# A change to a kernel

A Trainium2 kernel in raw Bass. Each change is traced through the code before it is run; then its result is given, and at the end why.

## The inputs

From the reference program:

~~~python
kernel_name = 'mk_gnn_ffn_d2_gnn_r8_8fb75c'
~~~

The reference program's inputs, by name, type and shape:

~~~text
x: float32 [1250, 512]
src: int32 [20000]
dst: int32 [20000]
edge_weight: float32 [20000]
L0_gnn_eps: float32 []
L0_gnn_W1: float32 [512, 1024]
L0_gnn_b1: float32 [1024]
L0_gnn_g1: float32 [1024]
L0_gnn_be1: float32 [1024]
L0_gnn_W2: float32 [1024, 512]
L0_gnn_b2: float32 [512]
L0_gnn_g2: float32 [512]
L0_gnn_be2: float32 [512]
L0_ffn_gate_w: float32 [1, 512, 8]
L0_ffn_experts: float32 [8, 512, 512]
L1_gnn_weight: float32 [512, 512]
L1_ffn_rw: float32 [7, 512]
L1_ffn_rb: float32 [7]
L1_ffn_w1: float32 [8, 512, 2048]
L1_ffn_b1: float32 [8, 2048]
L1_ffn_w2: float32 [8, 2048, 512]
L1_ffn_b2: float32 [8, 512]
~~~

## The kernel

This version passes the check below. Parts that the changes do not touch are left out, as marked.

~~~python
from contextlib import ExitStack
import numpy as np
import concourse.bass as bass
from concourse import mybir
F32 = mybir.dt.float32
F32R = mybir.dt.float32r
F16 = mybir.dt.float16
BF16 = mybir.dt.bfloat16
I32 = mybir.dt.int32
ACT = mybir.ActivationFunctionType
ALU = mybir.AluOpType
X = mybir.AxisListType.X
N = 1250
D = 512
TR = 125
NT = N // TR
# ... lines 17 to 21 left out
WIN = 32
NW = -(-N // WIN)
NC = NT * 128
ND = NW * WIN
# ... lines 26 to 32 left out
PLACES = 160
NP = NE * PLACES
CH = PLACES // 2
NG = NP // 128
# ... lines 37 to 41 left out
BLOCKS = [(0, 418), (418, 834), (834, 1250)]
BW = 418
# ... lines 44 to 87 left out
X_AT = 9728
REG = X_AT + NT * D * 4
A1_END = REG + NT * ND * 4
XN_AT = REG + 6 * NT * ND + 2 * NT * D * 4 + 2 * KD * N * 4 + 4096
A0_BYTES = NT * ND * 2
# ... lines 93 to 96 left out
class Room:
    def __init__(self, nc, start):
        self.nc, self.next = nc, start
    def __call__(self, name, shape, dtype):
        width = {F32: 4, F32R: 4, I32: 4, F16: 2, BF16: 2}[dtype]
        start = -(-self.nc.sbuf_base // 32) * 32
        buffer = self.nc.alloc_sbuf_tensor_at(name, shape, dtype, offset=start + self.next)
        self.next += -(-int(np.prod(shape[1:])) * width // 32) * 32
        return buffer
class Steps:
    def __init__(self, semaphore):
        self.engine, self.semaphore, self.n = None, semaphore, 0
    def on(self, engine):
        self.engine = engine
# ... lines 111 to 115 left out
    def wait(self, n=None):
# ... lines 117 to 126 left out
def phase_edges(nc, sem, g):
    room = Room(nc, g.scratch_at)
# ... lines 129 to 257 left out
def phase_adjacency(nc, sem, g):
    room = Room(nc, g.scratch_at)
    S = room("src_onehot", [EB, SLOTS, NC], BF16)
# ... lines 261 to 276 left out
    x_copied = sem("a_x_copied")
# ... lines 278 to 284 left out
    with nc.Block() as block:
# ... lines 286 to 379 left out
        def _(q):
            q.sem_inc(parts_free, 2)
            for w in range(NW):
# ... lines 383 to 388 left out
                q.tensor_tensor(g.A1T[:, :, w * WIN:(w + 1) * WIN], T[:, :, :], WP[:, par, :, 2, :],
# ... lines 390 to 436 left out
def phase_gnn0(nc, sem, g):
# ... lines 438 to 442 left out
    W1_lo = Room(nc, A1_END + A0_BYTES + 6 * 4096)("W1_lo", [128, 2, KD, 128], F32R)
    W1_hi = Room(nc, A1_END + A0_BYTES + 7 * 4096)("W1_hi", [128, 2, KD, 128], F32R)
    raw = [Room(nc, A1_END + A0_BYTES + (9 - p) * 4096)(f"W1_raw{p}", [128, KD, 256], F32) for p in range(2)]
    W2_first = Room(nc, A1_END + A0_BYTES + 8 * 4096)("W2_cut_first", [128, 2, 2, D], F32R)
    W2_rest = Room(nc, A1_END + A0_BYTES + 2 * ROWS + COLS)("W2_cut_rest", [128, KH0 - 2, 2, D], F32R)
    room = Room(nc, A1_END + 2 * COLS)
    hhi = room("h1_hi", [128, RING2, BW], F32R)
    hlo = room("h1_lo", [128, RING2, BW], F32R)
    assert room.next <= A1_END + A0_BYTES + 6 * 4096
# ... lines 452 to 497 left out
    with nc.Block() as block:
# ... lines 499 to 530 left out
        def _(a):
            def drain0(b):
                lo, hi = BLOCKS[b]
# ... lines 534 to 537 left out
            def drain1(m):
# ... lines 539 to 541 left out
                for b, (lo, hi) in enumerate(BLOCKS):
                    a.activation(g.h1[:, m, lo:hi], g.psum[:, bank1(m, b), 0:hi - lo], ACT.Relu,
                                 bias=bn.shift[:, m:m + 1], scale=bn.scale[:, m:m + 1]).then_inc(m1_drained, 1)
            def cut_hidden(i):
                b, k = order2[i]
                lo, hi = BLOCKS[b]
# ... lines 548 to 551 left out
            def drain2(b):
                lo, hi = BLOCKS[b]
# ... lines 554 to 560 left out
            for i, (b, k) in enumerate(order0):
                if k == 2 and b:
                    drain0(b - 1)
                lo, hi = BLOCKS[b]
# ... lines 565 to 590 left out
        def _(t):
            for i, (b, k) in enumerate(order0):
                lo, hi = BLOCKS[b]
# ... lines 594 to 613 left out
            for m in range(KH0):
# ... lines 615 to 619 left out
                for b, (lo, hi) in enumerate(BLOCKS):
# ... lines 621 to 627 left out
            for i, (b, k) in enumerate(order2):
                lo, hi = BLOCKS[b]
# ... lines 630 to 647 left out
        def _(v):
            s = g.steps.on(v)
            def drain0(b):
                lo, hi = BLOCKS[b]
# ... lines 652 to 666 left out
            def norm1(m):
                v.wait_ge(m1_summed, m + 1)
                for b, (lo, hi) in enumerate(BLOCKS):
# ... lines 670 to 677 left out
            def cut2(i):
                b, k = order2[i]
                lo, hi = BLOCKS[b]
# ... lines 681 to 721 left out
            for b, (lo, hi) in enumerate(BLOCKS):
# ... lines 723 to 754 left out
def phase_route(nc, sem, g, produce, rows):
    room = Room(nc, g.route_at)
# ... lines 757 to 759 left out
    assert room.next <= g.route_end
    room = Room(nc, g.route_at2)
# ... lines 762 to 770 left out
    small = Room(nc, g.route_small)
# ... lines 772 to 805 left out
        for to, of in ((ident16, g.ident), (ones16, g.ones), (upto16, g.upto), (blk16, g.blk16)):
            s.mark(v.tensor_copy(to[:, :], of))
        at.steps_made = s.mark(v.tensor_copy(step16[:, :], g.digits[:, DG_STEP:DG_END]))
    with nc.Block() as block:
# ... lines 810 to 904 left out
        def _(t):
            def gate_part(j):
                b, d = divmod(j, KD)
                lo, hi = BLOCKS[b]
# ... lines 909 to 912 left out
            def gate_turn(b):
                t.wait_ge(copied, b + 1)
                for i in ((0, 1, 2), (3, 4, 5), (6, 7, 8, 9))[b]:
                    ins = t.transpose(g.psum[0:TR, 7, i * NE:(i + 1) * NE], gT[:, i * TR:(i + 1) * TR],
                                      g.ident[0:NE, 0:NE])
                return ins
            for i in range(NT):
                if i >= 4:
                    t.wait_ge(added, i - 3)
                produce(t, i, g.psum[0:TR, i % 4, :]).then_inc(produced, 1)
                if 3 <= i < 9:
                    gate_part(2 * i - 6)
                    gate_part(2 * i - 5)
            gate_turn(0)
            gate_turn(1)
            gate_turn(2).then_inc(moved, 1)
            for i in range(SINKHORN):
                t.wait_ge(to_sum, i + 1)
                t.matmul(g.psum[0:TR, 6, 0:NE], g.ones[0:TR, 0:TR], colsum[:, :], start=True,
                         stop=True).then_inc(moved, 1)
            t.wait_ge(g.steps.semaphore, at.steps_made)
            for c in range(2):
                t.matmul(g.psum[:, 7, 16 + c:17 + c], ident16[:, :],
                         step16[:, DG_FIRST - DG_STEP + c:DG_FIRST - DG_STEP + c + 1], start=c == 0, stop=False,
                         skip_group_check=True)
            t.wait_ge(g.steps.semaphore, at.planned)
            for i in range(NT):
                ins = t.transpose(g.psum[:, i // 2, i % 2 * TR:(i % 2 + 1) * TR],
                                  P16[:, i, :, :].rearrange("p e c -> p (e c)"), g.ident[0:TR, 0:TR])
            ins.then_inc(moved, 1)
            for r in range(len(SHIFTS)):
                column = g.psum[:, 7, 16:17] if r < HIGH else g.psum[:, 7, 17:18]
                t.wait_ge(g.steps.semaphore, at.tried[r])
                t.matmul(column, ident16[:, :], step16[:, r:r + 1], start=False, stop=False, skip_group_check=True)
                t.wait_ge(to_count, r + 1)
                t.matmul(column, blk16[:, :], enough[:, :], start=False, stop=True,
                         skip_group_check=True).then_inc(counted, 1)
            def over_tokens(bank, weights, of):
                return t.matmul(g.psum[0:TR, bank, 0:NE * NT], weights[0:TR, 0:TR], flat(of[:, :, :]), start=True,
                                stop=True)
            t.wait_ge(g.steps.semaphore, at.threshold)
            t.matmul(g.psum[0:TR, 7, 0:NE], g.ones[:, 0:TR], diag[:, :], start=True, stop=True).then_inc(back, 1)
            t.wait_ge(g.steps.semaphore, at.compared)
            over_tokens(7, ones16, above)
            over_tokens(6, ones16, equal)
            over_tokens(5, upto16, equal).then_inc(back, 1)
            t.wait_ge(g.steps.semaphore, at.active)
            over_tokens(6, ones16, active)
            over_tokens(5, upto16, active).then_inc(back, 1)
        @block.scalar
        def _(a):
            for i in range(NT + 2):
                j = i - 2
                if i < NT:
                    deviation(a, g, stats, i)
                if 0 <= j < NT:
                    a.wait_ge(stats.ready, stats.after(j))
                    norm_rows(a, g, rows, j).then_inc(normed, 1)
                if i in (5, 7, 9):
                    b = (i - 5) // 2
                    lo, hi = BLOCKS[b]
                    a.wait_ge(gated, b + 1)
                    a.activation(gT[:, lo:hi], g.psum[0:NE, 4 + b, 0:hi - lo], ACT.Copy).then_inc(copied, 1)
        @block.gpsimd
        def _(q):
            q.memset(zero_rows[:, :], 0.0).then_inc(zeroed, 1)
            q.wait_ge(g.w_loaded[0], 16)
            q.tensor_copy(g.ewhi0[:, :, :], g.eraw[:, 0]).then_inc(w_hi, 1)
            q.wait_ge(w_hi, 1)
            q.tensor_tensor(g.ewlo0[:, :, :], g.eraw[:, 0], g.ewhi0[:, :, :].bitcast(F32),
                            ALU.subtract).then_inc(w_lo, 1)
        @block.sync
        def _(sp):
            for e in range(2):
                sp.dma_start(g.eraw[:, e], g.experts[e].rearrange("(k p) d -> p k d", p=128)).then_inc(
                    g.w_loaded[e], 16)
            sp.wait_ge(zeroed, 1)
            sp.dma_start(g.placed_d.rearrange("(t p) d -> p t d", p=128),
                         zero_rows[:, :].unsqueeze(1).to_broadcast([128, NG, D])).then_inc(g.placed_zero, 16)
            sp.wait_ge(w_lo, 1)
# ... lines 993 to 999 stand in the diff
        self.lo_cut = sem("g1_lo")
        self.used = sem("g1_used")
        self.summed = sem("g1_summed")
# ... lines 1003 to 1008 stand in the diff
        if i >= self.RING:
            a.wait_ge(self.used, i - self.RING + 1)
        a.activation(g.a1hi[:, i % self.RING, 0:hi - lo], g.A1T[0:TR, k, lo:hi], ACT.Copy).then_inc(self.hi_cut, 1)
    def scalar_drain(self, a, b):
        g, (lo, hi) = self.g, BLOCKS[b]
        a.wait_ge(self.summed, b + 1)
        for d in range(KD):
            a.activation(g.gthi[:, d, lo:hi], g.psum[:, b % 2 * 4 + d, 0:hi - lo], ACT.Copy).then_inc(self.t_hi, 1)
    def scalar_rest(self, a):
        for i in range(NT, 3 * NT):
            if i % NT == 2:
                self.scalar_drain(a, i // NT - 1)
            self.scalar_chunk(a, i)
        self.scalar_drain(a, 2)
    def vector_chunk(self, v, i):
# ... lines 1024 to 1030 stand in the diff
        for d in range(KD):
            v.wait_ge(self.t_hi, b * KD + d + 1)
            v.tensor_tensor(g.gtlo[:, d, lo:hi], g.psum[:, b % 2 * 4 + d, 0:hi - lo],
                            g.gthi[:, d, lo:hi].bitcast(F32), ALU.subtract).then_inc(self.t_lo, 1)
    def vector_rest(self, v):
        for i in range(NT, 3 * NT):
            if i % NT == 3:
                self.vector_drain(v, i // NT - 1)
            self.vector_chunk(v, i)
        self.vector_drain(v, 2)
    def tensor(self, t, rows_cut):
        g = self.g
        for i, (b, k) in enumerate(self.order):
            lo, hi = BLOCKS[b]
            if b == 0:
                t.wait_ge(rows_cut, k + 1)
            if k == 0 and b == 2:
                t.wait_ge(self.t_lo, KD)
            t.wait_ge(self.lo_cut, i + 1)
# ... lines 1050 to 1056 stand in the diff
                t.matmul(g.psum[:, b % 2 * 4 + 3, 0:2], g.zeros[:, :], g.zeros[:, 0:2], start=False,
                         stop=True, skip_group_check=True).then_inc(self.summed, 1)
def turn_groups():
    return [(t, c, min(4, NT - c)) for t in range(NT) for c in range(t, NT, 4)]
def turn_tensor(t, g, turned, moved):
    A = g.A1T
    for i, (r, c0, n) in enumerate(turn_groups()):
        if i >= 4:
            t.wait_ge(moved, 2 * (i - 3))
        for j in range(n):
            t.transpose(g.psum[0:TR, i % 4 * 2, j * TR:(j + 1) * TR],
                        A[0:TR, c0 + j, r * TR:(r + 1) * TR], g.ident[0:TR, 0:TR])
            ins = t.transpose(g.psum[0:TR, i % 4 * 2 + 1, j * TR:(j + 1) * TR],
                              A[0:TR, r, (c0 + j) * TR:(c0 + j + 1) * TR], g.ident[0:TR, 0:TR])
        ins.then_inc(turned, 1)
def turn_scalar(a, g, turned, moved):
    A = g.A1T
    for i, (r, c0, n) in enumerate(turn_groups()):
        a.wait_ge(turned, i + 1)
        a.activation(A[0:TR, r, c0 * TR:(c0 + n) * TR], g.psum[0:TR, i % 4 * 2, 0:n * TR],
                     ACT.Copy).then_inc(moved, 1)
        a.wait_ge(moved, 2 * i + 1)
        a.activation(A[0:TR, c0:c0 + n, r * TR:(r + 1) * TR],
                     g.psum[0:TR, i % 4 * 2 + 1, 0:n * TR].rearrange("p (c w) -> p c w", c=n),
                     ACT.Copy).then_inc(moved, 1)
def phase_experts(nc, sem, g):
    sent = sem("x_sent")
    turned_a = sem("x_turned_a")
    moved_a = sem("x_moved_a")
    turned = sem("x_turned")
    x_hi = sem("x_hi")
    x_lo = sem("x_lo")
    w_hi = sem("x_whi")
    w_lo = sem("x_wlo")
# ... lines 1091 to 1097 stand in the diff
    normed = sem("x_normed")
    r_hi = sem("x_rhi")
    r_lo = sem("x_rlo")
    w2_in = sem("x_w")
    wt = sem("x_wt")
# ... lines 1103 to 1108 stand in the diff
        @block.gpsimd
        def _(q):
            q.wait_ge(g.placed_zero, 16)
            for t in range(NT):
                q.indirect_dma_start(g.placed_d[:, :], bass.IndirectOffsetOnAxis(ap=g.place_to[:, t:t + 1], axis=0),
                                     g.c_rows[:, t, :], None, bounds_check=NP - 1, oob_is_err=False
                                     ).then_inc(sent, 16)
            for i in range(4):
                q.wait_ge(stored[i], 16 * 4)
            q.wait_ge(x_lo, NG)
# ... lines 1119 to 1125 stand in the diff
            for i in range(NG // 2):
                sp.dma_start(g.g_rows[:, 2 * i:2 * i + 2, :],
                             g.placed_d[i * 256:(i + 1) * 256, :].rearrange("(t p) d -> p t d", p=128)
                             ).then_inc(back[i], 16)
            sp.wait_ge(x_lo, NG)
            sp.dma_start(g.W_rows[:, :, :], g.gnn1_weight.rearrange("(o p) d -> p o d", p=128)).then_inc(w2_in, 16)
            for c in range(2 * NE):
                if c % 2 == 0 and c // 2 + 3 < NE:
                    e = c // 2 + 3
                    sp.wait_ge(w_lo, e - 2)
                    sp.dma_start(g.eraw[:, e % 2], g.experts[e].rearrange("(k p) d -> p k d", p=128)).then_inc(
                        g.w_loaded[e % 2], 16)
                sp.wait_ge(copied, c + 1)
                sp.dma_start(g.results_d[c * CH:(c + 1) * CH, :], g.y_rows[:, c % 4, :]).then_inc(stored[c % 4], 16)
        @block.scalar
        def _(a):
            def cut_w(e):
                a.wait_ge(g.w_loaded[e % 2], 16 * (e // 2 + 1))
                if e >= 2:
                    a.wait_ge(summed, 2 * (e - 1))
                else:
                    a.wait_ge(sent, 16 * NT)
                a.activation(cut_buffers(e)[0][:, :, :], g.eraw[:, e % 2], ACT.Copy).then_inc(w_hi, 1)
            turn_scalar(a, g, turned_a, moved_a)
            cut_w(1)
            for i in range(NG):
                a.wait_ge(turned, i + 1)
                a.activation(g.gxhi[:, :, i * 128:(i + 1) * 128],
                             g.psum[:, i % 4, :].rearrange("p (k c) -> p k c", k=KD), ACT.Copy).then_inc(x_hi, 1)
            for e in range(NE):
                if 1 <= e < NE - 1:
                    cut_w(e + 1)
                for h in range(2):
                    c = 2 * e + h
                    a.wait_ge(summed, c + 1)
                    if c >= 4:
                        a.wait_ge(stored[c % 4], 16 * (c // 4))
                    a.activation(g.y_rows[:, c % 4, :], g.psum[0:CH, 4 + c % 4, :], ACT.Copy).then_inc(copied, 1)
# ... lines 1164 to 1176 stand in the diff
        @block.vector
        def _(v):
            def cut_w(e):
                hi, lo = cut_buffers(e)
                v.wait_ge(w_hi, e)
                v.tensor_tensor(lo[:, :, :], g.eraw[:, e % 2], hi[:, :, :].bitcast(F32),
                                ALU.subtract).then_inc(w_lo, 1)
            s = g.steps.on(v)
            cut_w(1)
            for i in range(NG):
                v.wait_ge(x_hi, i + 1)
                c = slice(i * 128, (i + 1) * 128)
                v.tensor_tensor(g.gxlo[:, :, c], g.psum[:, i % 4, :].rearrange("p (k c) -> p k c", k=KD),
                                g.gxhi[:, :, c].bitcast(F32), ALU.subtract).then_inc(x_lo, 1)
            for e in range(2, NE):
                cut_w(e)
            for k in range(KD):
# ... lines 1194 to 1203 stand in the diff
                    v.wait_ge(added, t + 1)
                norm.step(t)
                if t >= 3:
# ... lines 1207 to 1213 stand in the diff
            turn_tensor(t, g, turned_a, moved_a)
            t.wait_ge(moved_a, 2 * len(turn_groups()))
            for i in range(NG):
                t.wait_ge(back[i // 2], 16)
                if i >= 4:
                    t.wait_ge(x_lo, i - 3)
                for k in range(KD):
                    ins = t.transpose(g.psum[:, i % 4, k * 128:(k + 1) * 128],
                                      g.g_rows[:, i, k * 128:(k + 1) * 128], g.ident[:, :])
                ins.then_inc(turned, 1)
            for e in range(NE):
                hi, lo = cut_buffers(e)
                if e:
                    t.wait_ge(w_lo, e)
                for h in range(2):
                    c = 2 * e + h
                    if h == 0:
                        t.wait_ge(x_lo, -(-(e + 1) * PLACES // 128))
                    if c >= 4:
                        t.wait_ge(copied, c - 3)
                    at = slice(c * CH, (c + 1) * CH)
                    for k in range(KD):
                        ins = cut_products(t, g.psum[0:CH, 4 + c % 4, :], (g.gxhi[:, k, at], g.gxlo[:, k, at]),
                                           (hi[:, k, :], lo[:, k, :]), k == 0, k == KD - 1)
                    ins.then_inc(summed, 1)
            t.wait_ge(w2_in, 16)
            for k in range(KD):
                for o in range(KD):
                    ins = t.transpose(g.psum[:, k, o * 128:(o + 1) * 128],
                                      g.W_rows[:, o, k * 128:(k + 1) * 128], g.ident[:, :])
                ins.then_inc(wt, 1)
            t.wait_ge(wt_lo, KD)
            t.wait_ge(copied, 2 * NE)
            gather.tensor(t, r_lo)
PAIRS = HID1 // 256
STEPS = 48
def tree_buffers(nc, g, low, middle, high):
    room = Room(nc, low)
    g.xchi = room("x_sums_hi", [128, 7, 2, TBW], F32R)
    sums_at = room.next
    g.xclo = room("x_sums_lo", [128, 7, 2, TBW], F32R)
    g.xcsum = Room(nc, sums_at)("x_sums", [128, 7, 2, TBW], F32)
    acc_at = room.next
    g.acc = room("acc", [128, KD, N], F32)
    g.xf = Room(nc, acc_at)("f_xT", [128, KD, N], F32)
    leaf_at = room.next
    g.leafb = room("leaf_all", [128, N], F32)
    g.node_z = Room(nc, leaf_at)("node_z", [7, N], F32)
    g.low_end = room.next
    room = Room(nc, middle)
    g.p1 = room("first_product", [128, TBW], F32)
    g.u2 = room("second_sum", [128, TBW], F32)
    g.u3 = room("third_sum", [128, TBW], F32)
    g.G0 = room("gelu_block0", [128, 2, TBW], F32)
    g.hhi = room("hidden_hi", [128, HRING, BW], F32R)
    g.hlo = room("hidden_lo", [128, HRING, BW], F32R)
    g.x2hi = room("x_block2_hi", [128, KD, BW], F32R)
    g.x2lo = room("x_block2_lo", [128, KD, BW], F32R)
    s1hi = room("w1_sums_hi1", [128, 4, 2, 128], F32R)
    sums_at = room.next
    s1lo = room("w1_sums_lo1", [128, 4, 2, 128], F32R)
    s1 = Room(nc, sums_at)("w1_sums1", [128, 4, 2, 128], F32)
    ytmp_at = room.next
    g.ytmp = room("y_scaled", [128, KD, BW], F32)
    g.leaf_rows = Room(nc, ytmp_at)("leaf_by_expert", [NE, N], F32)
    g.w2hi = room("w2_hi", [128, 2, 2, D], F32R)
    g.w2lo = room("w2_lo", [128, 2, 2, D], F32R)
    g.G1 = room("gelu_block1", [128, 4, TBW], F32)
    g.G2 = room("gelu_block2", [128, 4, BW], F32)
    g.middle_end = room.next
    room = Room(nc, high)
    g.raw1 = room("w1_raw", [128, KD, 256], F32)
    g.raw2 = room("w2_raw", [128, 2, D], F32)
    g.w1hi = room("w1_hi", [128, 2, KD, 256], F32R)
    g.w1lo = room("w1_lo", [128, 2, KD, 256], F32R)
    s0hi = room("w1_sums_hi0", [128, 4, 2, 128], F32R)
    sums_at = room.next
    s0lo = room("w1_sums_lo0", [128, 4, 2, 128], F32R)
    s0 = Room(nc, sums_at)("w1_sums0", [128, 4, 2, 128], F32)
    g.shi, g.slo, g.ssum = (s0hi, s1hi), (s0lo, s1lo), (s0, s1)
# ... lines 1294 to 1298 left out
def phase_tree(nc, sem, g, produce, rows):
# ... lines 1300 to 1387 left out
    with nc.Block() as block:
# ... lines 1389 to 1473 left out
        def _(a):
# ... lines 1475 to 1529 left out
            def gelu_2(G, j):
# ... lines 1531 to 1534 left out
                a.activation(g.G2[:, m, :], g.psum[:, BANK_B if j else BANK_A, 0:BW], ACT.Gelu,
# ... lines 1536 to 1580 left out
        def _(t):
# ... lines 1582 to 1644 left out
            def product_2(G, j):
# ... lines 1646 to 1650 left out
                for k in range(KD):
                    ins = cut_products(t, g.psum[:, BANK_B if j else BANK_A, 0:BW],
# ... lines 1653 to 1918 left out
def gnn_ffn_kernel(nc, x, src, dst, edge_weight, gnn0_eps, gnn0_W1, gnn0_b1, gnn0_g1, gnn0_be1, gnn0_W2,
                   gnn0_b2, gnn0_g2, gnn0_be2, gate_w, experts, gnn1_weight, rw, rb, w1, b1, w2, b2,
                   consts_d, bits_d, out):
    with ExitStack() as ctx:
        def sem(name):
            return ctx.enter_context(nc.semaphore(name))
# ... lines 1925 to 1936 left out
        keep = Room(nc, 0)
# ... lines 1938 to 1947 left out
        g.place0 = g.small[:, C_PLACE:C_PLACE + NE]
        g.first16 = g.small[:, C_FIRST:C_FIRST + NE]
        g.not_first_tile = g.small[:, C_MASK:C_MASK + NE * NT]
        g.far = g.small[:, C_FAR:C_FAR + 1]
        g.digits = keep("digits", [128, DG_END], F32)
        g.eps0 = keep("eps0", [128, 1], F32)
        g.vecrows = keep("vecrows", [96, 128], F32)
        g.b1rows = keep("b1rows", [128, 128], F32)
        g.gate = keep("gate", [128, KD, NE], F32)
        g.rb_col = keep("rb_col", [7, 1], F32)
        g.vecs = keep("vecs", [128, 96], F32)
        g.b1v, g.g1v, g.be1v = g.vecs[:, 0:8], g.vecs[:, 8:16], g.vecs[:, 16:24]
        g.b2v, g.g2v, g.be2v = g.vecs[:, 24:28], g.vecs[:, 28:32], g.vecs[:, 32:36]
        g.b1cols = keep("b1cols", [128, 128], F32)
        g.b2half = keep("b2half", [128, 32], F32)
        g.zeros = keep("zeros", [128, 128], BF16)
        g.x_gates = keep("x_gates", [TR, (NT + 1) * NE], F32)
        g.gate_base = keep("gate_base", [TR, NT, NE], F32)
        g.bounds = keep("bounds", [1, 2 * NW], I32)
        g.key = keep("key", [EB, NB + SLOTS], F32)
        g.share = keep("share", [TR, NT], F32)
        g.place_to = keep("place_to", [TR, NT], I32)
        g.place_from = keep("place_from", [TR, NT], I32)
        g.stats = keep("stats", [TR, NT, 6], F32)
        g.meanvar = keep("meanvar", [TR, NT, 2], F32)
        g.dev = keep("dev", [TR, NT], F32)
        g.shift = keep("norm_shift", [TR, NT], F32)
        g.eps_col = keep("eps_col", [128, 1], F32)
        g.rstd = keep("rstd", [TR, NT], F32)
        bn = g.bn = Record()
        bn.stats = keep("bn_stats", [128, 12, 6], F32)
        bn.mv = keep("bn_mv", [128, 2], F32)
        bn.mv4 = keep("bn_mv4", [128, KD, 2], F32)
        bn.a = keep("bn_var", [128, KH0], F32)
        bn.b = keep("bn_mean", [128, KH0], F32)
        bn.c = keep("bn_dev", [128, KH0], F32)
        bn.d = keep("bn_rdev", [128, KH0], F32)
        bn.scale = keep("bn_scale", [128, KH0], F32)
        bn.shift = keep("bn_shift", [128, KH0], F32)
        g.route_small = keep.next
        assert keep.next + 32 * 20 <= X_AT, keep.next
        g.x_rows = Room(nc, X_AT)("x_rows", [TR, NT, D], F32)
        room = Room(nc, REG)
        g.A1T = room("A1T", [128, NT, ND], F32)
        g.A0T = room("A0T", [128, NT, ND], BF16)
        g.D_all = room("dst_onehot", [EB, NB + SLOTS, 4, WIN], BF16)
        g.D_flat = g.D_all[:, :, :, :].rearrange("p b a w -> p (b a w)")
        g.i10 = room("i10", [EB, NC], F16)
        g.scratch_at = room.next
        g.xn = Room(nc, XN_AT)("xn", [TR, NT, D], F32)
        phase_edges(nc, sem, g)
        phase_adjacency(nc, sem, g)
        room = Room(nc, A1_END + A0_BYTES)
        g.rows_cut = room("xn_hi_lo", [TR, NT, 2, D], F32R)
        g.thi = room("hT_hi", [128, KD, N], F32R)
        g.tlo = room("hT_lo", [128, KD, N], F32R)
        g.a0chunk = room("A0_chunk", [TR, 2, BW], F32R)
        g.gate_part = room("gate_part", [TR, NT, NE], F32)
        assert room.next <= XN_AT
        g.h1 = Room(nc, A1_END)("h1", [128, KH0, N], F32)
        g.y_at = A1_END + A0_BYTES + 2 * ROWS
        g.yT = Room(nc, g.y_at)("yT", [128, KD, N], F32)
        g.W2_raw = Room(nc, XN_AT + 4096)("W2_raw", [128, KH0, D], F32)
        phase_gnn0(nc, sem, g)
        room = Room(nc, A1_END)
        g.eraw = room("expert_raw", [128, 2, KD, D], F32)
        g.ewhi0 = room("expert_hi0", [128, KD, D], F32R)
        g.ewlo0 = room("expert_lo0", [128, KD, D], F32R)
        places_at = room.next
        g.c_rows = room("c_rows", [TR, NT, D], F32)
        g.route_at, g.route_end, g.route_at2 = room.next, g.y_at, g.y_at
        assert room.next <= g.y_at
        room = Room(nc, g.y_at + COLS)
        g.gT = room("gates_T", [NE, N], F32)
        g.route_at2 = room.next
        room = Room(nc, places_at)
        g.g_rows = room("rows_by_place", [128, NG, D], F32)
        fetched_at = room.next
        g.gxhi = room("xT_by_place_hi", [128, KD, NP], F32R)
        g.gxlo = room("xT_by_place_lo", [128, KD, NP], F32R)
# ... lines 2028 to 2033 stand in the diff
        g.w_loaded = [sem("expert_loaded0"), sem("expert_loaded1")]
        g.placed_zero = sem("placed_zero")
        phase_route(nc, sem, g, turn_y(g), g.c_rows)
        room = Room(nc, A1_END)
        g.xn1 = Room(nc, room.next)("d_rows", [TR, NT, D], F32)
        room.next += ROWS
        rows_end = room.next
        g.WThi = room("WT_hi", [128, KD, D], F32R)
        g.WTlo = room("WT_lo", [128, KD, D], F32R)
        g.gthi = room("aggT_hi", [128, KD, N], F32R)
        g.gtlo = room("aggT_lo", [128, KD, N], F32R)
        assert room.next >= fetched_at + ROWS
# ... lines 2046 to 2053 stand in the diff
        assert g.low_end <= rows_end and g.middle_end <= f_rows_at + ROWS
        f_rows = Room(nc, f_rows_at)("f_rows", [TR, NT, D], F32)
        phase_tree(nc, sem, g, project(g), f_rows)
def kernel(**inputs):
    import concourse.bacc as bacc
    from concourse.bass_utils import run_bass_kernel_spmd
    nc = bacc.Bacc("TRN2", target_bir_lowering=False, num_devices=1)
    names = {
        "gnn0_eps": "L0_gnn_eps", "gnn0_W1": "L0_gnn_W1", "gnn0_b1": "L0_gnn_b1", "gnn0_g1": "L0_gnn_g1",
        "gnn0_be1": "L0_gnn_be1", "gnn0_W2": "L0_gnn_W2", "gnn0_b2": "L0_gnn_b2", "gnn0_g2": "L0_gnn_g2",
        "gnn0_be2": "L0_gnn_be2", "gate_w": "L0_ffn_gate_w", "experts": "L0_ffn_experts",
        "gnn1_weight": "L1_gnn_weight", "rw": "L1_ffn_rw", "rb": "L1_ffn_rb", "w1": "L1_ffn_w1",
        "b1": "L1_ffn_b1", "w2": "L1_ffn_w2", "b2": "L1_ffn_b2",
    }
    consts, bits = shape_constants()
    arrays, drams = {}, {}
    for name in INPUTS:
        a = {"consts_d": consts, "bits_d": bits}.get(name)
        if a is None:
            a = np.ascontiguousarray(inputs[names.get(name, name)])
            a = a.reshape(1) if a.ndim == 0 else a
        arrays["in_" + name] = a
        drams[name] = nc.dram_tensor("in_" + name, a.shape, mybir.dt.from_np(a.dtype), kind="ExternalInput").ap()
    drams["out"] = nc.dram_tensor("out_rows", (N, D), F32, kind="ExternalOutput").ap()
    gnn_ffn_kernel(nc, **drams)
    got = run_bass_kernel_spmd(nc, [arrays], core_ids=[0])
    return got.results[0]["out_rows"]
~~~

## The check

Each version is built for the chip and then run in the instruction-level simulator with its race detector on. The run must end, and the outputs must be finite and agree with the reference within bounds. A version can fail by a data race, a semaphore race, a deadlock, NaN or inf, wrong values, a read of memory that it has not written, or a refusal by the build. The simulator fills memory that was never written with NaN and refuses most reads of bytes that still belong to an earlier tile. The race detector takes semaphore waits and drains, with what follows from them, as order. Queue order serves between TensorE's matmuls and transposes, except in the row-tile case below; on another engine it does not order a compute instruction's write after an earlier compute instruction's read, whatever the distance. It also counts as data races, when nothing orders them, two engines on one PSUM bank and 32-partition quadrant, reads included; two matmuls from different row tiles of one tiling mode into one bank and quadrant; and two Pool instructions in which different Q7 cores both read or both write the same 16 partitions, the cores being counted from each operand's start partition. A wait on an engine's compute instruction covers its earlier compute instructions. Most reads of SBUF or PSUM bytes last written under another tensor's name are refused, padding included.

## Change 1, to the kernel above

~~~diff
--- before.py
+++ after.py
@@ -993,7 +993,8 @@
             sp.dma_start(g.eraw[:, 0], g.experts[2].rearrange("(k p) d -> p k d", p=128)).then_inc(
                 g.w_loaded[0], 16)
 class Gather1:
-    RING = 3
+    RING = 7
+    AHEAD = 5
     def __init__(self, sem, g):
         self.g = g
         self.hi_cut = sem("g1_hi")
@@ -1003,6 +1004,9 @@
         self.t_hi = sem("g1_thi")
         self.t_lo = sem("g1_tlo")
         self.order = [(b, k) for b in range(3) for k in range(NT)]
+    def low_part(self, i):
+        b, k = self.order[i]
+        return self.g.A1lo[0:TR, k, BLOCKS[b][0]:BLOCKS[b][1]]
     def scalar_chunk(self, a, i):
         g, (b, k) = self.g, self.order[i]
         lo, hi = BLOCKS[b]
@@ -1024,7 +1028,7 @@
         g, (b, k) = self.g, self.order[i]
         lo, hi = BLOCKS[b]
         v.wait_ge(self.hi_cut, i + 1)
-        v.tensor_tensor(g.a1lo[:, i % self.RING, 0:hi - lo], g.A1T[0:TR, k, lo:hi],
+        v.tensor_tensor(self.low_part(i), g.A1T[0:TR, k, lo:hi],
                         g.a1hi[:, i % self.RING, 0:hi - lo].bitcast(F32), ALU.subtract).then_inc(self.lo_cut, 1)
     def vector_drain(self, v, b):
         g, (lo, hi) = self.g, BLOCKS[b]
@@ -1050,7 +1054,7 @@
             for d in range(KD):
                 f = slice(d * 128, (d + 1) * 128)
                 ins = cut_products(t, g.psum[:, b % 2 * 4 + d, 0:hi - lo], (g.r1hi[:, k, f], g.r1lo[:, k, f]),
-                                   (g.a1hi[:, i % self.RING, 0:hi - lo], g.a1lo[:, i % self.RING, 0:hi - lo]),
+                                   (g.a1hi[:, i % self.RING, 0:hi - lo], self.low_part(i)),
                                    k == 0, k == NT - 1)
             ins.then_inc(self.used, 1)
             if k == NT - 1:
@@ -1091,7 +1095,7 @@
     summed = sem("x_summed")
     copied = sem("x_copied")
     stored = [sem("x_stored0"), sem("x_stored1"), sem("x_stored2"), sem("x_stored3")]
-    fetched = [sem(f"x_fetched{i}") for i in range(NT // 2)]
+    fetched = [sem(f"x_fetched{i}") for i in range(NT // 2 + 1)]
     back = [sem(f"x_back{i}") for i in range(NG // 2)]
     added = sem("x_added")
     stats = g.norm.next_rows()
@@ -1103,6 +1107,8 @@
     wt_hi = sem("x_wt_hi")
     wt_lo = sem("x_wt_lo")
     gather = Gather1(sem, g)
+    def arrival(t):
+        return t if t < 2 else 1 + t // 2
     def cut_buffers(e):
         return (g.ewhi0, g.ewlo0) if e % 2 == 0 else (g.ewhi1, g.ewlo1)
     with nc.Block() as block:
@@ -1119,7 +1125,7 @@
             for t in range(NT):
                 q.indirect_dma_start(g.fetched_rows[:, t, :], None, g.results_d[:, :],
                                      bass.IndirectOffsetOnAxis(ap=g.place_from[:, t:t + 1], axis=0),
-                                     bounds_check=NP - 1, oob_is_err=False).then_inc(fetched[t // 2], 16)
+                                     bounds_check=NP - 1, oob_is_err=False).then_inc(fetched[arrival(t)], 16)
         @block.sync
         def _(sp):
             sp.wait_ge(sent, 16 * NT)
@@ -1164,13 +1170,16 @@
             for k in range(KD):
                 a.wait_ge(wt, k + 1)
                 a.activation(g.WThi[:, k, :], g.psum[:, k, :], ACT.Copy).then_inc(wt_hi, 1)
+            for i in range(gather.AHEAD):
+                gather.scalar_chunk(a, i)
             for t in range(NT + 2):
                 if t >= 2:
                     a.wait_ge(stats.ready, stats.after(t - 2))
                     norm_rows(a, g, g.xn1, t - 2).then_inc(normed, 1)
                     a.wait_ge(normed, t - 1)
                     a.activation(g.r1hi[:, t - 2, :], g.xn1[:, t - 2, :], ACT.Copy).then_inc(r_hi, 1)
-                    gather.scalar_chunk(a, t - 2)
+                    if t - 2 + gather.AHEAD < NT:
+                        gather.scalar_chunk(a, t - 2 + gather.AHEAD)
                 if t < NT:
                     deviation(a, g, stats, t)
             gather.scalar_rest(a)
@@ -1194,10 +1203,12 @@
                 v.wait_ge(wt_hi, k + 1)
                 v.tensor_tensor(g.WTlo[:, k, :], g.psum[:, k, :], g.WThi[:, k, :].bitcast(F32),
                                 ALU.subtract).then_inc(wt_lo, 1)
+            for i in range(gather.AHEAD):
+                gather.vector_chunk(v, i)
             norm = NormSteps(v, s, g, stats)
             for t in range(NT + 3):
                 if t < NT:
-                    v.wait_ge(fetched[t // 2], 32)
+                    v.wait_ge(fetched[arrival(t)], 16 if t < 2 else 32)
                     v.scalar_tensor_tensor(out=g.x_rows[:, t, :], in0=g.fetched_rows[:, t, :],
                                            scalar=g.share[:, t:t + 1], in1=g.x_rows[:, t, :],
                                            op0=ALU.mult, op1=ALU.add).then_inc(added, 1)
@@ -1207,7 +1218,8 @@
                     v.wait_ge(r_hi, t - 2)
                     v.tensor_tensor(g.r1lo[:, t - 3, :], g.xn1[:, t - 3, :], g.r1hi[:, t - 3, :].bitcast(F32),
                                     ALU.subtract).then_inc(r_lo, 1)
-                    gather.vector_chunk(v, t - 3)
+                    if t - 3 + gather.AHEAD < NT:
+                        gather.vector_chunk(v, t - 3 + gather.AHEAD)
             gather.vector_rest(v)
         @block.tensor
         def _(t):
@@ -2028,6 +2040,7 @@
         g.ewhi1 = room("expert_hi1", [128, KD, D], F32R)
         g.ewlo1 = room("expert_lo1", [128, KD, D], F32R)
         g.y_rows = room("expert_results", [CH, 4, D], F32)
+        results_end = room.next
         g.fetched_rows = Room(nc, fetched_at)("fetched_rows", [TR, NT, D], F32)
         g.placed_d = nc.dram_tensor("rows_by_place_d", (NP, D), F32).ap()
         g.results_d = nc.dram_tensor("expert_results_d", (NP, D), F32).ap()
@@ -2046,8 +2059,9 @@
         g.r1hi = room("d_rows_hi", [TR, NT, D], F32R)
         f_rows_at = room.next - ROWS
         g.r1lo = room("d_rows_lo", [TR, NT, D], F32R)
-        g.a1hi = room("A1_hi", [TR, 3, BW], F32R)
-        g.a1lo = room("A1_lo", [TR, 3, BW], F32R)
+        room.next = max(room.next, results_end)
+        g.a1hi = room("A1_hi", [TR, Gather1.RING, BW], F32R)
+        g.A1lo = Room(nc, REG)("A1T_lo", [128, NT, ND], F32R)
         g.W_rows = Room(nc, places_at + KD * D * 4)("W_rows", [128, KD, D], F32)
         phase_experts(nc, sem, g)
         tree_buffers(nc, g, REG, rows_end, f_rows_at + ROWS)
~~~

### Trace

1. Hunks in order.
- `Gather1`: RING 3 to 7, AHEAD = 5.
- `low_part(i)`: slice of `A1lo` at rows 0:125, tile k, columns of block b.
- `vector_chunk` writes `low_part(i)` instead of ring `a1lo`.
- The matmul reads `low_part(i)`.
- `fetched`: 5 semaphores become 6, indexed by `arrival(t)`.
- The gpsimd fetch increments `fetched[arrival(t)]`.
- Scalar: chunks 0..4 before the row loop, then chunk t+3 inside it.
- Vector: the same with chunk t+2, and new wait values on `fetched`.
- Layout: `results_end`; `a1hi` [125, 7, 418] no lower than `results_end`; `A1lo` at REG.

2. `A1lo` placement. `A1T` is the first buffer of `Room(nc, REG)`, shape [128, NT, ND] F32. `A1lo` has the same base, shape and width, so `low_part(i)` is exactly the bytes of `g.A1T[0:TR, k, lo:hi]`. The subtraction is in place. Would a later chunk read overwritten data? `order` visits each (b, k) once and the blocks 0-418, 418-834, 834-1250 are disjoint, so each A1T piece is read only by its own scalar cut and its own subtraction. The scalar cut finishes before the write: `v.wait_ge(self.hi_cut, i + 1)`.

3. Is the in-place form sound on VectorE? Output and in0 coincide element for element. An fp32 `tensor_tensor` runs at 1x according to the Trainium skill's page on VectorE perf modes, so the split-halves hazard of the 2-port modes does not arise. Both inputs start at partition 0 and both are in SBUF. The output is F32R, as the matmul operand needs. Names: A1T bytes are read as A1T (last written by `turn_scalar`), then written as `A1lo` and read by the matmul as `A1lo`. `tree_buffers` lays `x_sums` and `x_sums_lo` on the same bytes in a similar manner. Closed.

4. Earlier accesses of A1T against the moved cuts. The scalar cut of chunk 0 now follows the `wt` loop. TensorE executes `t.wait_ge(moved_a, 2 * len(turn_groups()))` before the x transposes, and scalar waits `turned`, so all turn writes and all transpose reads of A1T are complete before chunk 0 on scalar. Vector follows through `hi_cut`. No hazard here.

5. Space. REG = 9728 + 20480 = 30208; A1_END = 30208 + 51200 = 81408. `stored` reaching 64 over four slots gives 16 halves, so NE = 8, NP = 1280, NG = 10. Relative to A1_END: eraw 16384, ewhi0 and ewlo0 to 32768 (`places_at`), g_rows to 53248 (`fetched_at`), gxhi 73728, gxlo 94208, ewhi1 102400, ewlo1 110592, y_rows 118784 = `results_end`. The second layout: xn1 20480, WThi 28672, WTlo 36864, gthi 56864, gtlo 76864, r1hi 97344, r1lo 117824. The max gives 118784. `a1hi` takes 7*418*4 = 11704, padded to 11712, ending at 130496, which is 211904 from the base. The existing `xn` is at XN_AT = 30208 + 76800 + 40960 + 40000 + 4096 = 192064 and ends at 212544. The new end is 640 bytes lower than one that already fits.

6. Do early `a1hi` writes hit live bytes? At old offset 117824 they would have touched y_rows, which DMA may still be storing. Starting at 118784 avoids y_rows, ewlo1 and the gx buffers; `fetched_rows` spans 53248 to 73728. What of the route phase's `zero_rows`, whose place is not printed? Its DMA ends before `q.wait_ge(g.placed_zero, 16)` passes, and scalar is later through `sent`, `back`, `turned`. Ordered.

7. The ring. Scalar chunk 7 takes slot 0 after `used` >= 1. Matmul 0 is then complete, and that matmul waited `lo_cut` >= 1, so the vector read of slot 0 is also complete. Chunk 29, slot 1, waits `used` >= 23, which is matmul 22, the slot's previous holder. Exact.

8. Could the cuts deadlock? Vector's first five chunks wait `hi_cut` 1..5, all issued by scalar without fetched rows. Scalar loop: t=2 cuts 5, t=3 cuts 6, t=4 cuts 7, t=5 cuts 8, t=6 cuts 9; the guard stops there. Chunk 7 at t=4 needs matmul 0, hence `r_lo` >= 1, made by vector at t=3 after `r_hi` 1 (scalar t=2). Vector at t=3 can want deviations only up to row 3, issued by scalar at its t=3. The bodies of `deviation` and `norm.step` are left out, but row 4 is not added before vector's t=4. Chunk 8 needs vector t=4, with deviation(4) issued at the end of scalar t=4; chunk 9 needs vector t=5 likewise. Vector cuts 5..9 at t=3..7: chunk 7 at t=5 needs scalar t=4, chunk 9 at t=7 needs scalar t=6. No cycle.

9. The rest. `scalar_rest` starts at 10 with `used` >= 4 (`r_lo` 4, vector t=6). Before chunk 12 the drain waits `summed` >= 1: matmuls 0..9, whose cuts are all issued earlier on both engines. Vector chunk 12 waits `hi_cut` 13, after scalar's drain; vector's drain comes before chunk 13. Matmul 20 waits `t_lo` >= 4, from that drain. Cuts 20 and 21 come before drain 1 and need at most `used` 15, available since block 1 writes banks 4-7. Counts from 0 to 29 are all produced once on both engines.

10. PSUM. The early cuts touch only SBUF. Block 0 in banks 0-3 still follows `t.wait_ge(wt_lo, KD)`, and block 1 in banks 4-7 follows `copied` 16. Unchanged.

11. Fetch semaphores. `arrival` maps 0, 1, 2-3, 4-5, 6-7, 8-9 to 0, 1, 2, 3, 4, 5: six semaphores, matching NT // 2 + 1. Waits are 16 for t = 0, 1 and 32 otherwise, each the full count. A partial completion cannot satisfy them. The total of semaphores used is not printed; one is added.

12. Overlaps with `fetched_rows`: gthi and gtlo are written only in drains, after `summed` >= 1, which needs `r_lo` 10 and so all ten adds. r1hi at 76864 lies over gxlo and ewhi1, dead once the fetch has started. Tree buffers at REG now cover `A1lo`, read until the last matmul; they belong to the next phase, whose edge also protects r1lo.

13. Weighing: no fault was found. The riskiest new access is the in-place write of `A1lo` over A1T, closed by `v.wait_ge(self.hi_cut, i + 1)` and by each chunk being visited once; next is `a1hi` beside y_rows, closed by `max(room.next, results_end)`. The forecast is a pass, with residual doubt in the unprinted norm helpers.

Verdict before the run: it passes the check (chance of passing: 90 in 100).

### Result

The version passed the check. It also gave the right result on a Trainium2 chip.

## Why change 1 passed

A near version failed with a data race:

~~~text
RaceCondition: Single-core race (core 0)
WRITE(A1_hi_9378) without proper synchronization with prior op READ(expert_results_8794) that updates x_stored3 to 64, but this WRITE only waited on x_stored3 >= 48. The prior op is SDMA packets on HWDGE queue of SP (qSPDynamicHW) engines 0,1,2,3,4,5,6,7,8,9,10,11,12,13,14,15 (#54 on engine 0).
Prior Instruction I-9501 :  SP DMACopy wait:S[x_copied]>=16 out=[dt.float32@expert_results_d_set+614400:[[512, 80], [1, 512]]] in=[dt.float32@expert_results_8794_set+1536:[[2048, 80], [1, 512]]] queue=qSPDynamicHW mode=Copy oob_is_err=True cce_op=AluOpType.bypass single_packet=False ant_dge_precooked=True  update:S[x_stored3]+=16
[cut]
~~~

From that version to this one:

~~~diff
--- before.py
+++ after.py
@@ -994,6 +994,6 @@
                 g.w_loaded[0], 16)
 class Gather1:
-    RING = 8
-    AHEAD = 6
+    RING = 7
+    AHEAD = 5
     def __init__(self, sem, g):
         self.g = g
@@ -2041,4 +2041,5 @@
         g.ewlo1 = room("expert_lo1", [128, KD, D], F32R)
         g.y_rows = room("expert_results", [CH, 4, D], F32)
+        results_end = room.next
         g.fetched_rows = Room(nc, fetched_at)("fetched_rows", [TR, NT, D], F32)
         g.placed_d = nc.dram_tensor("rows_by_place_d", (NP, D), F32).ap()
@@ -2059,4 +2060,5 @@
         f_rows_at = room.next - ROWS
         g.r1lo = room("d_rows_lo", [TR, NT, D], F32R)
+        room.next = max(room.next, results_end)
         g.a1hi = room("A1_hi", [TR, Gather1.RING, BW], F32R)
         g.A1lo = Room(nc, REG)("A1T_lo", [128, NT, ND], F32R)
~~~

The riskiest bytes are those of `a1hi`. Its first five writes now stand before the row loop. Relative to `A1_END`, `r1lo` ends at 117824, while `y_rows` spans 110592 to 118784 and its slot 3 starts at 116736. Without a floor, the first ring slot would cover the last 960 bytes of store slot 3.

The near version did that. Its message names `WRITE(A1_hi_9378)` against the store that reads `expert_results_8794` at offset 1536, which is slot 3, and raises `x_stored3` to 64. ScalarE had only waited for 48, from `a.wait_ge(stored[c % 4], 16 * (c // 4))` at c = 15, which protects the copy into the slot and not the store that follows.

`room.next = max(room.next, results_end)` starts the ring at 118784, so no byte is shared. The smaller ring and lead did not remove this overlap; the floor did.

In the kernel before the change `a1hi` also began at 117824. There each cut followed `a.wait_ge(stats.ready, ...)`, hence fetched rows, hence gpsimd's `q.wait_ge(stored[i], 16 * 4)`.

The deciding rule, from the message and the Trainium skill's page on DMA, is that a wait for a store's full semaphore count shows its source free, and a wait for the count before that store does not.

The trace in hindsight. The forecast was right. Step 6 decided it: at 117824 the early writes would meet `y_rows`, "which DMA may still be storing", and 118784 avoids them. Step 5's sums recount correctly: 118784 + 11712 = 130496, and 211904 is 640 below 212544. Step 6 on `zero_rows`, step 8 on `deviation` and `norm.step`, and step 11 on the semaphore total rested on left-out lines. The pass settles these for the simulator, and the correct chip result shows that the program builds, ends and computes properly there.

To carry over. When writes are hoisted ahead of a wait chain, lay their byte range over the buffers that outgoing DMAs still read, and check for a wait on each store's last full count or for disjoint addresses.
